# Self-waits on the Pool engine around the half-partition split of x, in a raw Bass graph-attention, residual and layernorm kernel

A Trainium2 kernel in raw Bass, reviewed for correctness before it was run.

## The reference

~~~python
import numpy as np
import jax
import jax.numpy as jnp
def _softmax(x, axis=-1):
    return jax.nn.softmax(x, axis=axis)
def _gelu(x):
    return jax.nn.gelu(x, approximate=True)
def _silu(x):
    return jax.nn.silu(x)
def _sigmoid(x):
    return jax.nn.sigmoid(x)
def _layernorm(x, axis=-1, eps=1e-05):
    m = jnp.mean(x, axis=axis, keepdims=True)
    v = jnp.var(x, axis=axis, keepdims=True)
    return (x - m) / jnp.sqrt(v + eps)
def _scatter_add(tgt, idx, src, axis=0):
    return tgt.at[idx].add(src)
def _segment_sum(src, seg, n):
    return jax.ops.segment_sum(src, seg, n)
kernel_name = 'mk_adj_resnorm_d1_adj_r2_9a4d7a'
def setup_inputs(seed: int=0):
    np.random.seed(seed)
    _w = jnp.asarray
    def _rec_inputs():
        import jax
        import jax.numpy as jnp
        _gk = jax.random.key(seed)
        x = -0.0005207 + 1.001 * jax.random.normal(jax.random.fold_in(_gk, 1), (8, 1024, 64), jnp.float32)
        _a = jax.random.bernoulli(jax.random.fold_in(_gk, 2), 0.0078125, (1024, 1024))
        _a = jnp.logical_or(_a, jnp.swapaxes(_a, -1, -2))
        _a = jnp.logical_or(_a, jnp.eye(1024, dtype=bool))
        _af = _a.astype(jnp.float32)
        _af = _af * jax.random.uniform(jax.random.fold_in(_gk, 3), (1024, 1024), jnp.float32, 0.05, 1)
        adj = _af
        return (x, adj)
    x, adj = _rec_inputs()
    def _L0_gnn_setup():
        import jax, jax.numpy as jnp
        import numpy as np
        B, N, C_IN, C_OUT = (16, 1024, 64, 64)
        key = jax.random.key(seed)
        ks = jax.random.split(key, 7)
        scale = 1.0 / np.sqrt(C_IN)
        return {'x': jax.random.normal(ks[0], (B, N, C_IN), dtype=jnp.float32), 'adj': jax.random.uniform(ks[1], (N, N), dtype=jnp.float32), 'Wq': jax.random.normal(ks[2], (C_OUT, C_IN), dtype=jnp.float32) * scale, 'bq': jax.random.normal(ks[3], (C_OUT,), dtype=jnp.float32) * scale, 'Wk': jax.random.normal(ks[4], (C_OUT, C_IN), dtype=jnp.float32) * scale, 'bk': jax.random.normal(ks[5], (C_OUT,), dtype=jnp.float32) * scale, 'Wv': jax.random.normal(ks[6], (C_OUT, C_IN), dtype=jnp.float32) * scale}
    _L0_gnn_all = _L0_gnn_setup()
    _L0_gnn_in = {k: v for k, v in _L0_gnn_all.items() if k in ('Wq', 'bq', 'Wk', 'bk', 'Wv')}
    del _L0_gnn_all
    return {'x': x, 'adj': adj, 'L0_gnn_Wq': _L0_gnn_in['Wq'], 'L0_gnn_bq': _L0_gnn_in['bq'], 'L0_gnn_Wk': _L0_gnn_in['Wk'], 'L0_gnn_bk': _L0_gnn_in['bk'], 'L0_gnn_Wv': _L0_gnn_in['Wv']}
def reference(x, adj, L0_gnn_Wq, L0_gnn_bq, L0_gnn_Wk, L0_gnn_bk, L0_gnn_Wv):
    import jax
    import jax.numpy as jnp
    def _L0_gnn_ref(x, adj, Wq, bq, Wk, bk, Wv):
        import jax, jax.numpy as jnp
        import numpy as np
        B, N, C_IN, C_OUT = (16, 1024, 64, 64)
        Q = jnp.einsum('bnc,oc->bno', x, Wq) + bq
        K = jnp.einsum('bnc,oc->bno', x, Wk) + bk
        V = jnp.einsum('bnc,oc->bno', x, Wv)
        score = jnp.einsum('bnc,bmc->bnm', Q, K)
        score = jax.nn.softmax(score, axis=1)
        score = jnp.einsum('bnm,mc->bnc', score, adj)
        out = jnp.einsum('bnm,bmc->bnc', score, V)
        return out
    x = _layernorm(x + _L0_gnn_ref(x, adj, L0_gnn_Wq, L0_gnn_bq, L0_gnn_Wk, L0_gnn_bk, L0_gnn_Wv), axis=-1)
    return x
_drawn_inputs = setup_inputs
def setup_inputs(seed=0):
    import zlib
    import numpy as np
    out = dict(_drawn_inputs(seed))
    spreads = {}
    factors = {}
    for name, (base, spread) in spreads.items():
        noise = np.random.default_rng([zlib.crc32(name.encode()), seed]).standard_normal(out[name].shape)
        drawn = base * np.exp(spread * noise) if base else spread * noise
        out[name] = jnp.asarray(drawn.astype(out[name].dtype))
    for name, factor in factors.items():
        out[name] = (out[name] * factor).astype(out[name].dtype)
    return out
~~~

## The kernel before

This version failed with a data race:

~~~text
RaceCondition: Serialization hazard (Pool instruction with Q7 core 0 reading SBUF partitions 64-79 then Pool instruction with Q7 core 4 reading SBUF partitions 64-79): the earlier instruction is Pool instruction #7 and engine Pool is only synchronized with Pool instructions through #5 when the current instruction issues; two Q7 cores both reading, or both writing, the same 16 SBUF partitions at the same time can corrupt data and hang the Pool engine (seen on trn2 hardware). Make the Pool engine wait for the earlier instruction's completion before it issues the current one.
Earlier instruction:
I-1359 :  PL TensorTensor wait:S[x_rounded]>=1 out=[dt.float32r@x_split_set+65536:[[1024, 64], [1, 1024]]] in=[dt.float32@x_raw_set+65536:[[1024, 64], [1, 1024]], dt.float32@x_split_set+65536:[[1024, 64], [1, 1024]]] op=AluOpType.subtract  update:S[x_split_done]++1
Current instruction:
I-1361 :  PL TensorTensor wait:S[xn_rounded]>=3 out=[dt.float32r@xn_low_set+2048:[[4096, 128], [1, 1024]]] in=[dt.float32@x_nodes_set+2048:[[4096, 128], [1, 1024]], dt.float32@xn_high_set+2048:[[4096, 128], [1, 1024]]] op=AluOpType.subtract  update:S[xn_split_g]++1
~~~

~~~python
from contextlib import ExitStack
import concourse.bass as bass
from concourse import mybir
F32 = mybir.dt.float32
F32R = mybir.dt.float32r
ALU = mybir.AluOpType
ACT = mybir.ActivationFunctionType
AX_X = mybir.AxisListType.X
B, N, C = 8, 1024, 64
P = 128
NCH = N // P
BANK = 512
HALVES = N // BANK
STEPS = NCH // 2
EPS = 1e-5
SCORE_BUFS = 2
Y_BANKS = 2
RAW_ADJ = 4
ADJ_BUFS = 2
HEAD = 2
def bits(ap):
    return ap.bitcast(F32)
def gnn_resnorm_kernel(nc: bass.Bass, xT, xn, adjT, wqT, bq, wkT, bk, wvT, out):
    ctx = ExitStack()
    with ctx:
        def sb(name, shape, dt=F32):
            return ctx.enter_context(nc.sbuf_tensor(name, shape, dt))
        def pb(name, shape):
            return ctx.enter_context(nc.psum_tensor(name, shape, F32))
        def sem(name):
            return ctx.enter_context(nc.semaphore(name))
        w_raw = sb("w_raw", [P, 2, P])
        w_high = sb("w_high", [P, 2, P], F32R)
        w_low = sb("w_low", [P, 2, P], F32R)
        wv = sb("wv", [P, P])
        bias = sb("bias", [P, 2])
        x_raw = sb("x_raw", [P, N])
        x_split = sb("x_split", [P, N], F32R)
        q_high = sb("q_high", [P, N], F32R)
        q_low = sb("q_low", [P, N], F32R)
        k_split = sb("k_split", [P, N], F32R)
        x_nodes = sb("x_nodes", [P, NCH, B * C])
        xn_high = sb("xn_high", [P, NCH, B * C], F32R)
        xn_low = sb("xn_low", [P, NCH, B * C], F32R)
        adj_raw = sb("adj_raw", [P, RAW_ADJ, NCH * P])
        adj_high = sb("adj_high", [P, ADJ_BUFS, NCH * P], F32R)
        adj_low = sb("adj_low", [P, ADJ_BUFS, NCH * P], F32R)
        ax = sb("ax", [P, NCH, B * C])
        ax_scaled = sb("ax_scaled", [P, 2, NCH, C])
        probs = sb("probs", [P, 2, NCH, N])
        neg_max = sb("neg_max", [P, 2, NCH])
        sums = sb("sums", [P, 2, NCH])
        recip = sb("recip", [P, 2, NCH])
        agg = sb("agg", [P, N])
        y = sb("y", [P, NCH, C])
        cent = sb("cent", [P, NCH, C])
        square = sb("square", [P, NCH, C])
        normed = sb("normed", [P, NCH, C])
        y_sum = sb("y_sum", [P, NCH])
        neg_mean = sb("neg_mean", [P, NCH])
        sq_sum = sb("sq_sum", [P, NCH])
        var_eps = sb("var_eps", [P, NCH])
        rstd = sb("rstd", [P, NCH])
        neg_half = sb("neg_half", [P, NCH])
        start_mark = sb("start_mark", [P, SCORE_BUFS + Y_BANKS])
        scores = [pb(f"scores{i}", [P, N]) for i in range(SCORE_BUFS)]
        acc = pb("acc", [P, N])
        misc = pb("misc", [P, N])
        w_landed = sem("w_landed")
        x_landed = sem("x_landed")
        xn_landed = [sem(f"xn_landed{i}") for i in range(4)]
        adj_landed = [sem(f"adj_landed{i}") for i in range(RAW_ADJ)]
        out_stored = sem("out_stored")
        q_projected = sem("q_projected")
        k_projected = sem("k_projected")
        scores_ready = sem("scores_ready")
        ax_ready = sem("ax_ready")
        aggregated = sem("aggregated")
        mixed = sem("mixed")
        w_rounded = sem("w_rounded")
        x_rounded = sem("x_rounded")
        xn_rounded = sem("xn_rounded")
        adj_rounded = sem("adj_rounded")
        q_rounded = sem("q_rounded")
        k_rounded = sem("k_rounded")
        exp_done = sem("exp_done")
        agg_copied = sem("agg_copied")
        w_split = sem("w_split")
        q_split = sem("q_split")
        k_split_done = sem("k_split_done")
        max_done = sem("max_done")
        ax_copied = sem("ax_copied")
        recip_done = sem("recip_done")
        residual_added = sem("residual_added")
        summed = sem("summed")
        mean_done = sem("mean_done")
        var_summed = sem("var_summed")
        var_done = sem("var_done")
        rstd_done = sem("rstd_done")
        xn_split_v = sem("xn_split_v")
        constant_set = sem("constant_set")
        x_split_done = sem("x_split_done")
        xn_split_g = sem("xn_split_g")
        adj_split = sem("adj_split")
        ax_divided = sem("ax_divided")
        centered = sem("centered")
        squared = sem("squared")
        normalized = sem("normalized")
        XN_PARTS = len(xn_landed)
        XN_K = NCH // XN_PARTS
        def exp_count(batch, chunks):
            return batch * NCH + (chunks + SCORE_BUFS)
        def ax_count(group):
            return group + (1 + Y_BANKS)
        block = ctx.enter_context(nc.Block())
        @block.sync
        def _(sp):
            def load_x(batch):
                for half in range(2):
                    sp.dma_start(x_raw[half * C:(half + 1) * C, :], xT[batch]).then_inc(x_landed, 16)
            def load_adj(j):
                if j >= RAW_ADJ:
                    sp.wait_ge(adj_split, j - RAW_ADJ + 1)
                sp.dma_start(adj_raw[:, j % RAW_ADJ, :], adjT[j]).then_inc(adj_landed[j % RAW_ADJ], 16)
            load_x(0)
            for part in range(XN_PARTS):
                ks = slice(part * XN_K, (part + 1) * XN_K)
                sp.dma_start(x_nodes[:, ks, :], xn[:, ks, :]).then_inc(xn_landed[part], 16)
            for j in range(RAW_ADJ):
                load_adj(j)
            for b in range(1, HEAD + 1):
                sp.wait_ge(x_split_done, b)
                load_x(b)
            for j in range(RAW_ADJ, NCH):
                load_adj(j)
            def store(b):
                sp.wait_ge(normalized, b + 1)
                sp.dma_start(out[b], normed[:, :, :]).then_inc(out_stored, 16)
            with sp.Fori(0, (B - HEAD) // 2) as i:
                for par in range(2):
                    b = i * 2 + par
                    sp.wait_ge(x_split_done, b + HEAD + 1)
                    load_x((b + HEAD + 1) % B)
                    store(b)
            for b in range(B - HEAD, B):
                store(b)
            sp.wait_ge(out_stored, 16 * B)
            sp.wait_ge(x_landed, 32 * (B + 1))
        @block.tensor
        def _(pe):
            def project(batch):
                pe.wait_ge(x_split_done, batch + 1)
                for w, done in ((0, q_projected), (1, k_projected)):
                    for h in range(HALVES):
                        if w == 0:
                            pe.wait_ge(k_split_done, batch * HALVES)
                        else:
                            pe.wait_ge(q_split, batch * HALVES + (h + 1))
                        cols = slice(h * BANK, (h + 1) * BANK)
                        nc.tensor.matmul(misc[:, cols], w_high[:, w, :], x_split[:, cols],
                                         start=True, stop=False)
                        nc.tensor.matmul(misc[:, cols], w_low[:, w, :], x_split[:, cols],
                                         start=False, stop=True).then_inc(done, 1)
                    if w == 0:
                        yield
            def score(batch, u):
                if u == 0:
                    pe.wait_ge(q_split, batch * HALVES + HALVES)
                    pe.wait_ge(k_split_done, batch * HALVES + HALVES)
                for s in range(2):
                    j = 2 * u + s
                    pe.wait_ge(exp_done, exp_count(batch, j + 1 - SCORE_BUFS))
                    for h in range(HALVES):
                        cols = slice(h * BANK, (h + 1) * BANK)
                        keys = k_split[:, j * P:(j + 1) * P]
                        nc.tensor.matmul(scores[s][:, cols], keys, q_high[:, cols],
                                         start=True, stop=False)
                        last = nc.tensor.matmul(scores[s][:, cols], keys, q_low[:, cols],
                                                start=False, stop=True)
                    last.then_inc(scores_ready, 1)
            def adj_times_x(group, u):
                pe.wait_ge(adj_split, group + 1)
                pe.wait_ge(ax_copied, group + 1)
                rows = acc[:, (u % Y_BANKS) * BANK:(u % Y_BANKS + 1) * BANK]
                a, b = adj_high[:, u % ADJ_BUFS, :], adj_low[:, u % ADJ_BUFS, :]
                for k in range(NCH):
                    ms = slice(k * P, (k + 1) * P)
                    nc.tensor.matmul(rows, a[:, ms], xn_high[:, k, :], start=(k == 0), stop=False)
                    nc.tensor.matmul(rows, a[:, ms], xn_low[:, k, :], start=False, stop=False)
                    last = nc.tensor.matmul(rows, b[:, ms], xn_high[:, k, :], start=False,
                                            stop=(k == NCH - 1))
                last.then_inc(ax_ready, 1)
            def aggregate(b, par, u):
                if u == 0:
                    pe.wait_ge(ax_divided, b + 1)
                    pe.wait_ge(exp_done, exp_count(b, NCH))
                    pe.wait_ge(agg_copied, b)
                for h in range(HALVES):
                    for s in range(2):
                        last = nc.tensor.matmul(
                            acc[s * C:(s + 1) * C, h * BANK:(h + 1) * BANK],
                            ax_scaled[:, par, 2 * u + s, :],
                            probs[:, par, 2 * u + s, h * BANK:(h + 1) * BANK],
                            start=(u == 0), stop=(u == STEPS - 1))
                last.then_inc(aggregated, 1)
            def mix(b):
                pe.wait_ge(agg_copied, b + 1)
                for k in range(NCH):
                    last = nc.tensor.matmul(misc[:, k * P:(k + 1) * P], agg[:, k * P:(k + 1) * P],
                                            wv[:, :], start=True, stop=True)
                last.then_inc(mixed, 1)
            pe.wait_ge(w_split, 1)
            with pe.Fori(0, HEAD) as b:
                for _ in project(b):
                    pass
                score(b, 0)
                pe.wait_ge(xn_split_v, 2)
                pe.wait_ge(xn_split_g, 2)
                for u in range(STEPS):
                    adj_times_x(b * STEPS + u, u)
                    if u + 1 < STEPS:
                        score(b, u + 1)
            pe.wait_ge(ax_copied, ax_count(NCH - 1))
            with pe.Fori(0, (B - HEAD) // 2) as i:
                for par in range(2):
                    b = i * 2 + par
                    pe.wait_ge(residual_added, b)
                    projection = project(b + HEAD)
                    next(projection)
                    aggregate(b, par, 0)
                    for _ in projection:
                        pass
                    aggregate(b, par, 1)
                    score(b + HEAD, 0)
                    aggregate(b, par, 2)
                    score(b + HEAD, 1)
                    aggregate(b, par, 3)
                    score(b + HEAD, 2)
                    pe.wait_ge(k_split_done, (b + HEAD + 1) * HALVES)
                    mix(b)
                    score(b + HEAD, 3)
            for b in range(B - HEAD, B):
                for u in range(STEPS):
                    aggregate(b, b % 2, u)
                pe.wait_ge(residual_added, b)
                mix(b)
        @block.scalar
        def _(act):
            for w, (mat, vec) in enumerate(((wqT, bq), (wkT, bk))):
                for r in range(2):
                    for c in range(2):
                        act.dma_start(w_raw[r * C:(r + 1) * C, w, c * C:(c + 1) * C], mat).then_inc(w_landed, 16)
                    act.dma_start(bias[r * C:(r + 1) * C, w:w + 1], vec).then_inc(w_landed, 16)
            for r in range(2):
                for c in range(2):
                    act.dma_start(wv[r * C:(r + 1) * C, c * C:(c + 1) * C], wvT).then_inc(w_landed, 16)
            def round_x(batch):
                act.wait_ge(x_landed, batch * 32 + 32)
                act.wait_ge(k_projected, batch * HALVES)
                nc.scalar.activation(x_split[:, :], x_raw[:, :], ACT.Copy).then_inc(x_rounded, 1)
            def round_q(batch):
                for h in range(HALVES):
                    cols = slice(h * BANK, (h + 1) * BANK)
                    act.wait_ge(q_projected, batch * HALVES + (h + 1))
                    act.wait_ge(scores_ready, batch * NCH)
                    nc.scalar.activation(q_high[:, cols], misc[:, cols], ACT.Identity,
                                         bias=bias[:, 0:1]).then_inc(q_rounded, 1)
            def round_k(batch):
                for h in range(HALVES):
                    cols = slice(h * BANK, (h + 1) * BANK)
                    act.wait_ge(k_projected, batch * HALVES + (h + 1))
                    nc.scalar.activation(k_split[:, cols], misc[:, cols], ACT.Identity,
                                         bias=bias[:, 1:2]).then_inc(k_rounded, 1)
            def exps(batch, par, u, aggregating=None):
                if aggregating is not None:
                    act.wait_ge(aggregated, aggregating * STEPS + (u + 1))
                for s in range(2):
                    j = 2 * u + s
                    act.wait_ge(max_done, batch * NCH + (j + 1))
                    nc.scalar.activation(probs[:, par, j, :], scores[s][:, :], ACT.Exp,
                                         bias=neg_max[:, par, j:j + 1],
                                         accum_out=sums[:, par, j:j + 1]).then_inc(exp_done, 1)
            act.wait_ge(w_landed, 16 * 16)
            nc.scalar.activation(w_high[:, :, :], w_raw[:, :, :], ACT.Copy).then_inc(w_rounded, 1)
            round_x(0)
            for part in range(XN_PARTS):
                act.wait_ge(xn_landed[part], 16)
                ks = slice(part * XN_K, (part + 1) * XN_K)
                nc.scalar.activation(xn_high[:, ks, :], x_nodes[:, ks, :], ACT.Copy).then_inc(xn_rounded, 1)
            with act.Fori(0, HEAD) as b:
                round_q(b)
                round_k(b)
                for u in range(STEPS):
                    act.wait_ge(adj_landed[u], b * 16 + 16)
                    act.wait_ge(ax_copied, b * STEPS + (u + 1))
                    nc.scalar.activation(adj_high[:, u % ADJ_BUFS, :], adj_raw[:, u, :],
                                         ACT.Copy).then_inc(adj_rounded, 1)
                    exps(b, b, u)
                    if u == 1:
                        round_x(b + 1)
            with act.Fori(0, (B - HEAD) // 2) as i:
                for par in range(2):
                    b = i * 2 + par
                    round_q(b + HEAD)
                    round_k(b + HEAD)
                    exps(b + HEAD, par, 0, b)
                    round_x(b + HEAD + 1)
                    exps(b + HEAD, par, 1, b)
                    act.wait_ge(aggregated, b * STEPS + STEPS)
                    act.wait_ge(mixed, b)
                    nc.scalar.activation(agg[:, :], acc[:, :], ACT.Copy).then_inc(agg_copied, 1)
                    exps(b + HEAD, par, 2, b)
                    exps(b + HEAD, par, 3, b)
            for b in range(B - HEAD, B):
                act.wait_ge(aggregated, b * STEPS + STEPS)
                act.wait_ge(mixed, b)
                nc.scalar.activation(agg[:, :], acc[:, :], ACT.Copy).then_inc(agg_copied, 1)
        @block.vector
        def _(dve):
            for m in range(SCORE_BUFS):
                nc.vector.memset(start_mark[:, m:m + 1], 0.0).then_inc(exp_done, 1)
            for m in range(Y_BANKS):
                nc.vector.memset(start_mark[:, SCORE_BUFS + m:SCORE_BUFS + m + 1], 0.0).then_inc(ax_copied, 1)
            def split_q(batch):
                for h in range(HALVES):
                    cols = slice(h * BANK, (h + 1) * BANK)
                    dve.wait_ge(q_rounded, batch * HALVES + (h + 1))
                    nc.vector.scalar_tensor_tensor(
                        out=q_low[:, cols], in0=misc[:, cols], scalar=bias[:, 0:1],
                        in1=bits(q_high[:, cols]), op0=ALU.add, op1=ALU.subtract).then_inc(q_split, 1)
            def split_k(batch):
                for h in range(HALVES):
                    cols = slice(h * BANK, (h + 1) * BANK)
                    dve.wait_ge(k_rounded, batch * HALVES + (h + 1))
                    nc.vector.scalar_tensor_tensor(
                        out=k_split[C:P, cols], in0=misc[C:P, cols], scalar=bias[C:P, 1:2],
                        in1=bits(k_split[C:P, cols]), op0=ALU.add, op1=ALU.subtract).then_inc(k_split_done, 1)
            def maxima(batch, par, u):
                for s in range(2):
                    j = 2 * u + s
                    dve.wait_ge(scores_ready, batch * NCH + (j + 1))
                    nc.vector.tensor_reduce(neg_max[:, par, j:j + 1], scores[s][:, :], AX_X, ALU.max,
                                            negate=True).then_inc(max_done, 1)
            def reciprocals(batch, par):
                dve.wait_ge(exp_done, exp_count(batch, NCH))
                nc.vector.reciprocal(recip[:, par, :], sums[:, par, :]).then_inc(recip_done, 1)
            def residual_and_mean(b):
                dve.wait_ge(mixed, b + 1)
                dve.wait_ge(centered, b)
                nc.vector.tensor_tensor(y[:, :, :], misc[:, :].rearrange("p (k c) -> p k c", k=NCH)[:, :, 0:C],
                                        x_nodes[:, :, bass.ds(b * C, C)], ALU.add).then_inc(residual_added, 1)
                dve.wait_ge(residual_added, b + 1)
                nc.vector.tensor_reduce(y_sum[:, :], y[:, :, :], AX_X, ALU.add).then_inc(summed, 1)
                dve.wait_ge(summed, b + 1)
                nc.vector.tensor_scalar(neg_mean[:, :], y_sum[:, :], -1.0 / C, None, ALU.mult).then_inc(mean_done, 1)
            def inverse_deviation(b):
                dve.wait_ge(squared, b + 1)
                nc.vector.tensor_reduce(sq_sum[:, :], square[:, :, :], AX_X, ALU.add).then_inc(var_summed, 1)
                dve.wait_ge(var_summed, b + 1)
                nc.vector.tensor_scalar(var_eps[:, :], sq_sum[:, :], 1.0 / C, EPS, ALU.mult, ALU.add).then_inc(var_done, 1)
            dve.wait_ge(w_rounded, 1)
            nc.vector.tensor_tensor(w_low[:, :, :], w_raw[:, :, :], bits(w_high[:, :, :]), ALU.subtract).then_inc(w_split, 1)
            for part in range(XN_PARTS // 2):
                dve.wait_ge(xn_rounded, part + 1)
                ks = slice(part * XN_K, (part + 1) * XN_K)
                nc.vector.tensor_tensor(xn_low[:, ks, :], x_nodes[:, ks, :], bits(xn_high[:, ks, :]),
                                        ALU.subtract).then_inc(xn_split_v, 1)
            with dve.Fori(0, HEAD) as b:
                split_q(b)
                split_k(b)
                for u in range(STEPS):
                    maxima(b, b, u)
                    dve.wait_ge(ax_ready, b * STEPS + (u + 1))
                    nc.vector.tensor_copy(ax[:, b * STEPS + u, :],
                                          acc[:, (u % Y_BANKS) * BANK:(u % Y_BANKS + 1) * BANK]).then_inc(ax_copied, 1)
            reciprocals(0, 0)
            with dve.Fori(0, (B - HEAD) // 2) as i:
                for par in range(2):
                    b = i * 2 + par
                    split_q(b + HEAD)
                    split_k(b + HEAD)
                    reciprocals(b + 1, 1 - par)
                    maxima(b + HEAD, par, 0)
                    maxima(b + HEAD, par, 1)
                    maxima(b + HEAD, par, 2)
                    residual_and_mean(b)
                    maxima(b + HEAD, par, 3)
                    inverse_deviation(b)
            for b in range(B - HEAD, B):
                if b + 1 < B:
                    reciprocals(b + 1, (b + 1) % 2)
                residual_and_mean(b)
                inverse_deviation(b)
        @block.gpsimd
        def _(pool):
            def split_x(batch):
                pool.wait_ge(x_rounded, batch + 1)
                nc.gpsimd.tensor_tensor(x_split[C:P, :], x_raw[C:P, :], bits(x_split[C:P, :]),
                                        ALU.subtract).then_inc(x_split_done, 1)
            def divide_ax(b, par):
                pool.wait_ge(recip_done, b + 1)
                nc.gpsimd.tensor_tensor(ax_scaled[:, par, :, :], ax[:, :, bass.ds(b * C, C)],
                                        recip[:, par, :].unsqueeze(2).broadcast_to([P, NCH, C]),
                                        ALU.mult).then_inc(ax_divided, 1)
            def center_and_square(b):
                pool.wait_ge(mean_done, b + 1)
                nc.gpsimd.tensor_tensor(cent[:, :, :], y[:, :, :],
                                        neg_mean[:, :].unsqueeze(2).broadcast_to([P, NCH, C]),
                                        ALU.add).then_inc(centered, 1)
                pool.wait_ge(centered, b + 1)
                nc.gpsimd.tensor_tensor(square[:, :, :], cent[:, :, :], cent[:, :, :], ALU.mult).then_inc(squared, 1)
            def normalize(b):
                pool.wait_ge(var_done, b + 1)
                nc.gpsimd.tensor_tensor(rstd[:, :], var_eps[:, :], neg_half[:, :], ALU.pow).then_inc(rstd_done, 1)
                pool.wait_ge(rstd_done, b + 1)
                pool.wait_ge(out_stored, b * 16)
                nc.gpsimd.tensor_tensor(normed[:, :, :], cent[:, :, :],
                                        rstd[:, :].unsqueeze(2).broadcast_to([P, NCH, C]),
                                        ALU.mult).then_inc(normalized, 1)
            nc.gpsimd.memset(neg_half[:, :], -0.5).then_inc(constant_set, 1)
            pool.wait_ge(constant_set, 1)
            split_x(0)
            for part in range(XN_PARTS // 2, XN_PARTS):
                pool.wait_ge(xn_rounded, part + 1)
                ks = slice(part * XN_K, (part + 1) * XN_K)
                nc.gpsimd.tensor_tensor(xn_low[:, ks, :], x_nodes[:, ks, :], bits(xn_high[:, ks, :]),
                                        ALU.subtract).then_inc(xn_split_g, 1)
            with pool.Fori(0, HEAD) as b:
                for u in range(STEPS):
                    pool.wait_ge(adj_rounded, b * STEPS + (u + 1))
                    nc.gpsimd.tensor_tensor(adj_low[:, u % ADJ_BUFS, :], adj_raw[:, u, :],
                                            bits(adj_high[:, u % ADJ_BUFS, :]), ALU.subtract).then_inc(adj_split, 1)
                    if u == 1:
                        split_x(b + 1)
            pool.wait_ge(ax_copied, ax_count(NCH - 1))
            divide_ax(0, 0)
            with pool.Fori(0, (B - HEAD) // 2) as i:
                for par in range(2):
                    b = i * 2 + par
                    pool.wait_ge(aggregated, b * STEPS)
                    divide_ax(b + 1, 1 - par)
                    split_x(b + HEAD + 1)
                    center_and_square(b)
                    normalize(b)
            for b in range(B - HEAD, B):
                if b + 1 < B:
                    pool.wait_ge(aggregated, b * STEPS)
                    divide_ax(b + 1, (b + 1) % 2)
                center_and_square(b)
                normalize(b)
def kernel(x, adj, L0_gnn_Wq, L0_gnn_bq, L0_gnn_Wk, L0_gnn_bk, L0_gnn_Wv):
    import numpy as np
    import concourse.bacc as bacc
    from concourse.bass_utils import run_bass_kernel_spmd
    def laid(a):
        return np.ascontiguousarray(a)
    x, adj = np.asarray(x), np.asarray(adj)
    arrays = {
        "xT": laid(x.transpose(0, 2, 1)),
        "xn": laid(x.reshape(B, NCH, P, C).transpose(2, 1, 0, 3).reshape(P, NCH, B * C)),
        "adjT": laid(adj.reshape(NCH, P, NCH, P).transpose(0, 3, 2, 1).reshape(NCH, P, NCH * P)),
        "wqT": laid(np.asarray(L0_gnn_Wq).T),
        "bq": laid(np.asarray(L0_gnn_bq).reshape(C, 1)),
        "wkT": laid(np.asarray(L0_gnn_Wk).T),
        "bk": laid(np.asarray(L0_gnn_bk).reshape(C, 1)),
        "wvT": laid(np.asarray(L0_gnn_Wv).T),
    }
    nc = bacc.Bacc("TRN2", target_bir_lowering=False, num_devices=1)
    args = [nc.dram_tensor(name, a.shape, mybir.dt.from_np(a.dtype), kind="ExternalInput").ap()
            for name, a in arrays.items()]
    out = nc.dram_tensor("out", (B, P, NCH * C), F32, kind="ExternalOutput").ap()
    gnn_resnorm_kernel(nc, *args, out)
    r = run_bass_kernel_spmd(nc, [arrays], core_ids=[0])
    got = r.results[0]["out"]
    return laid(got.reshape(B, P, NCH, C).transpose(0, 2, 1, 3).reshape(B, N, C))
~~~

## The change

The change orders the Pool instructions that work on partitions 64–127 only (`split_x`) against the full 128-partition Pool instructions before and after them. `split_x` now waits for its own `x_split_done`. The two call sites that follow a full-width instruction without a wait first wait for that instruction's `adj_split` or `ax_divided`. The Q7 cores that serve the half-width instruction then never touch the same partitions at the same time as the cores of a neighbouring instruction.

~~~diff
--- before.py
+++ after.py
@@ -396,8 +396,9 @@
             def split_x(batch):
                 pool.wait_ge(x_rounded, batch + 1)
                 nc.gpsimd.tensor_tensor(x_split[C:P, :], x_raw[C:P, :], bits(x_split[C:P, :]),
                                         ALU.subtract).then_inc(x_split_done, 1)
+                pool.wait_ge(x_split_done, batch + 1)
             def divide_ax(b, par):
                 pool.wait_ge(recip_done, b + 1)
                 nc.gpsimd.tensor_tensor(ax_scaled[:, par, :, :], ax[:, :, bass.ds(b * C, C)],
                                         recip[:, par, :].unsqueeze(2).broadcast_to([P, NCH, C]),
@@ -430,16 +431,18 @@
                     pool.wait_ge(adj_rounded, b * STEPS + (u + 1))
                     nc.gpsimd.tensor_tensor(adj_low[:, u % ADJ_BUFS, :], adj_raw[:, u, :],
                                             bits(adj_high[:, u % ADJ_BUFS, :]), ALU.subtract).then_inc(adj_split, 1)
                     if u == 1:
+                        pool.wait_ge(adj_split, b * STEPS + (u + 1))
                         split_x(b + 1)
             pool.wait_ge(ax_copied, ax_count(NCH - 1))
             divide_ax(0, 0)
             with pool.Fori(0, (B - HEAD) // 2) as i:
                 for par in range(2):
                     b = i * 2 + par
                     pool.wait_ge(aggregated, b * STEPS)
                     divide_ax(b + 1, 1 - par)
+                    pool.wait_ge(ax_divided, b + 2)
                     split_x(b + HEAD + 1)
                     center_and_square(b)
                     normalize(b)
             for b in range(B - HEAD, B):
~~~

## The check

The check is the build for the chip, then a run in the instruction-level simulator with its race detector on. The run must end, and the outputs must be finite and agree with the reference within bounds. The ways it can end:

A. it passes
B. a data race: two accesses to the same memory (SBUF, PSUM or DRAM) that nothing orders, a PSUM bank conflict among them
C. a semaphore race: a wait that different increments can meet, or an increment or clear that is not ordered with a wait and can change what the wait sees
D. deadlock or hang: instructions wait on each other for ever, whether the build finds the cycle, the simulator stops, or the run times out
E. NaN or inf turns up in an output or on the way
F. wrong values: finite, but they differ from the reference by more than the check allows
G. a read of memory that was never written or still holds another tile's data, or an access out of bounds
H. the build refuses the kernel: no space, an operand or instruction that the hardware rules do not allow, or a check of the builder such as low-precision accumulation
I. the chip stops the program with an error

## The review, before the run

**Pool serialization, the area changed.** `split_x` starts at partition 64. The earlier report shows Q7 core 0 serving partitions 64–79 there, while core 4 serves them in a full-width instruction. Each boundary on both sides therefore needs a completed wait.
- After: `pool.wait_ge(x_split_done, batch + 1)` sits inside `split_x`, so all three call sites get it. Pool alone increments that semaphore, once per batch from 0 to 8, so the value batch+1 is exact.
- Before, prologue: the only earlier instruction is the memset, covered by `constant_set`.
- Before, HEAD loop: at u=1 the count is b*4+2, which is the `adj_low` split just issued. It also covers the `xn_low` splits before it.
- Before, main loop: `divide_ax(0, 0)` gives 1 and `divide_ax(b + 1, ...)` gives b+2, matching `pool.wait_ge(ax_divided, b + 2)`. `normalize(b-1)` is earlier in Pool order. The detector counts "through #n", so it is covered.
- The tail has no `split_x`.

**Deadlock.** The new waits only look back on Pool's own stream.
- The longest main-loop chain is `round_x(b+3)` ← `x_landed` ← SP `load_x(b+3)`. SP reaches that load after `store(b-1)` ← `normalize(b-1)` ← `inverse_deviation(b-1)`.
- All of those belong to trip b-1 on Pool and DVE, so there is no cycle.
- PE's `score(b+2, 2)` needs exps 2 and 3, which follow `round_x(b+3)` on ACT. This is safe for the same reason.

**Counts.**
- `w_landed`: 12+4 DMAs, 256.
- `x_landed`: 9 loads of 32, 288, equal to the last waits.
- `exp_done`: 2+64=66=`exp_count(7, 8)`.
- `ax_copied`: 2+8=10=`ax_count(7)`.
- `k_projected`: 16, which `round_x(8)` needs.
- `out_stored`: one store in flight at a time, through `pool.wait_ge(out_stored, b * 16)`.
- `exp_done` has two incrementing engines. ACT's first increment follows `max_done` from DVE, which comes after the memsets.

**PSUM.** The tensors fill all eight banks.
- `misc`: the q projection is read by ACT, then by DVE. PE overwrites it per bank after `q_split`. `mix(b)` waits `k_split_done` at (b+3)*2, and the next projection waits `residual_added`.
- `scores[s]`: PE waits until exp j-2 is done, and the maximum precedes the exp through `max_done`.
- `acc`: `ax_copied` guards it in HEAD, `aggregated` and `agg_copied` afterwards. The two 64-row groups in one bank lie in different quadrants, so their start flags do not clear each other (the Trainium skill, "PSUM — Partial Sum Buffer").

**SBUF reuse.**
- `x_split`: rewritten after `k_projected`.
- `x_raw`: reloaded after `x_split_done`.
- `q_high`, `q_low`, `k_split`: behind `scores_ready >= batch*8`.
- `probs`, `sums`: behind `aggregated`, which implies `ax_divided` and `recip_done`.
- `recip`: `split_q(b+2)` follows PE's `aggregate(b-1)`, hence `divide_ax(b-1)`.
- `ax_scaled`: behind `aggregated >= b*4`.
- `adj_high`, `adj_low`: behind `ax_copied`; `adj_raw` reloads wait `adj_split`.
- `y`, `neg_mean`: behind `centered >= b`; `var_eps`, `sq_sum`: behind `squared`.
- `normed`: behind `out_stored`.

**Least trusted place.** In the tail, `center_and_square(6)` and `(7)` overwrite `cent` after the previous `normalize` read it, and Pool does not wait on `normalized`. Both instructions span 128 partitions, so the same core reads and then writes each partition. The Trainium skill, "GPSIMD Engine Reference", says a core starts its share of the next instruction only after finishing its share of the previous one. That makes this write-after-read ordered. Same-engine read-after-write pairs all have waits (`centered`, `rstd_done`, `summed`, `var_summed` among them).

**Space, layout, numerics.**
- SBUF use is about 200 KiB per partition, and the previous version already built.
- `adjT[j][pcol, k*P+prow]` is the right stationary layout, and softmax runs over queries on the free axis.
- The even and odd chunk sums in the two halves of `agg` are added by the duplicated rows of `wv`.
- The scores use all four high/low products and adj·x uses three. Aggregation and mix are plain fp32.
- exp is taken after max subtraction, sums are at least about 1, and eps is added before the power.
- Every buffer that is read has been written in full.

Chances: A 0.87, B 0.06, C 0.01, D 0.02, E 0.005, F 0.02, G 0.005, H 0.01, I 0.00.

Forecast: A

## The result

The version failed with a data race.

~~~text
RaceCondition: Single-core race (core 0)
WRITE(cent) without proper synchronization with prior op READ(cent) which is Pool instruction #56, but this WRITE is only synchronized with Pool instructions through #55.
Prior Instruction I-1467 :  PL TensorTensor wait:S[out_stored]>=R[Pool_tmp_1464] out=[dt.float32@normed_set:[[512, 128], [1, 512]]] in=[dt.float32@cent_set:[[512, 128], [1, 512]], dt.float32@rstd_set:[[8, 128], [1, 8], [0, 64]]] op=AluOpType.mult  update:S[normalized]++1
Current Instruction I-1474 :  PL TensorTensor wait:S[mean_done]>=7 out=[dt.float32@cent_set:[[512, 128], [1, 512]]] in=[dt.float32@y_set:[[512, 128], [1, 512]], dt.float32@neg_mean_set:[[8, 128], [1, 8], [0, 64]]] op=AluOpType.add  update:S[centered]++1
~~~

## The repair

A later version passed the same check. Against the failing version:

~~~diff
--- before.py
+++ after.py
@@ -405,6 +405,7 @@
                                         ALU.mult).then_inc(ax_divided, 1)
             def center_and_square(b):
                 pool.wait_ge(mean_done, b + 1)
+                pool.wait_ge(normalized, b)
                 nc.gpsimd.tensor_tensor(cent[:, :, :], y[:, :, :],
                                         neg_mean[:, :].unsqueeze(2).broadcast_to([P, NCH, C]),
                                         ALU.add).then_inc(centered, 1)
~~~

## Why

**The fault.** `cent` is a single buffer. `normalize` reads it in the instruction that writes `normed`, and the next `center_and_square` overwrites it. In the tail, no wait carries the completion of that read to the write.

**Which trip.** The reported write carries `wait:S[mean_done]>=7`. The only Pool wait on that semaphore is `pool.wait_ge(mean_done, b + 1)`, so b is 6, the first trip of `for b in range(B - HEAD, B):`. The prior read waits on `out_stored` through a register, so it was built inside the `Fori`. The last `normalize` there is b = 5.

**The order in the tail.** After `normalize(5)`, Pool runs `pool.wait_ge(aggregated, b * STEPS)`, `divide_ax(7, 1)` and then `center_and_square(6)`. What those waits carry is as follows:
- `aggregated >= 24` leads back to `divide_ax` for batch 5 and, through `q_split` and DVE's `squared >= 5`, to `square(4)`, both well before the read.
- `recip_done >= 8` and `mean_done >= 7` come from DVE. The newest Pool work DVE has seen by then is `square(5)`, through `squared >= 6` in `inverse_deviation(5)`.
- Pool's own `rstd_done >= 6` covers the `rstd` instruction, directly in front of the `normed` one.

Pool is therefore known to be complete up to the `rstd` instruction and no further. That matches "only synchronized with Pool instructions through #55", with the read at #56. A wait that does cover the read, `pool.wait_ge(out_stored, b * 16)` with 96, stands in `normalize(6)`, after the write.

**Why the loop trips did not trip it.** By reading, they are covered at least twice. The new `pool.wait_ge(ax_divided, b + 2)` waits for a Pool instruction later than `normalize(b-1)`. In addition, `split_x(b + HEAD + 1)` waits for `x_rounded`. That goes back through `x_landed` to a load which SP issues only after `store(b-1)` has waited on `normalized`. The tail has neither `split_x` nor the `ax_divided` wait.

**The change under review.** It did not create the fault, since the tail lines are the same in both versions. The earlier run stopped at Pool's first `xn_low` instruction, right after `split_x(0)`, and never reached the tail. The three new waits deal with the half-width hazard, and that report is gone.

**The repair.** `pool.wait_ge(normalized, b)` in `center_and_square` waits until b `normed` instructions have completed. For b = 6 that includes `normed(5)`, and for b = 7 it includes `normed(6)`, so both tail trips are ordered. At b = 0 it is trivially met, and in the loop it repeats what is already known. It looks only at Pool's earlier work, so it cannot deadlock. It is the only line in the diff and the later version passed, so it decides the matter. It adds a real order and does not hide the report.

**Not settled.** The run stopped at b = 6. That b = 7 would also be reported follows from reading the code and was not run. No chip run shows whether the missing wait matters there.

## On a chip

Probably only the checker objects: both instructions span all 128 partitions, so each Q7 core overwrites only partitions that it read itself, and the Trainium skill, "GPSIMD Engine Reference", says a core starts its share of the next Pool instruction only after finishing its share of the one before. This rests on that page and on the access patterns in the report; no chip run is shown.

## The review in hindsight

The review found the exact place and called it the least trusted: "`center_and_square(6)` and `(7)` overwrite `cent` after the previous `normalize` read it, and Pool does not wait on `normalized`." It then closed the suspicion with "That makes this write-after-read ordered", and gave B only 0.06.

The step assumed that the race detector credits the in-order share of each Q7 core. Nothing shown said so. The skill page describes the chip, while the check was a simulator run with a detector that counts completed waits.

The review already had that rule in hand. For the loop it wrote: 'The detector counts "through #n", so it is covered.' Applying the same count to the tail would have shown the gap. The tail has `divide_ax(b + 1, (b + 1) % 2)` but no `ax_divided` wait after it, and the newest Pool completion known at `center_and_square(6)` is `rstd_done >= 6`, one instruction short of the read.

## What to carry to other kernels

Under a race detector that counts semaphore completions, as this one does for Pool, a same-engine overwrite of a buffer needs a wait that covers its last reader, or an explicit drain after that reader, even where the hardware may keep the two in order. When a steady loop is ordered only by a wait that serves something else, check the unrolled tail separately, because that wait may be missing there. A suspicion about a race check should be closed by a wait in the code, with its value counted, and an argument about the chip does not close it.
